# Row-tiled spread of the reciprocal deviations for paired groups, with a first-half semaphore, and a reordered PE stream in the expert loop

A Trainium2 kernel in raw Bass, reviewed for correctness before it was run.

## The reference

~~~python
import numpy as np
import jax
import jax.numpy as jnp
def _softmax(x, axis=-1):
    return jax.nn.softmax(x, axis=axis)
def _gelu(x):
    return jax.nn.gelu(x, approximate=True)
def _silu(x):
    return jax.nn.silu(x)
def _sigmoid(x):
    return jax.nn.sigmoid(x)
def _layernorm(x, axis=-1, eps=1e-05):
    m = jnp.mean(x, axis=axis, keepdims=True)
    v = jnp.var(x, axis=axis, keepdims=True)
    return (x - m) / jnp.sqrt(v + eps)
def _scatter_add(tgt, idx, src, axis=0):
    return tgt.at[idx].add(src)
def _segment_sum(src, seg, n):
    return jax.ops.segment_sum(src, seg, n)
kernel_name = 'mk_metaformer_d1_conv_nchw256_r4_142b62'
def setup_inputs(seed: int=0):
    np.random.seed(seed)
    _w = jnp.asarray
    def _rec_inputs():
        import jax
        import jax.numpy as jnp
        _gk = jax.random.key(seed)
        x = -0.0003929 + 0.9999 * jax.random.normal(jax.random.fold_in(_gk, 1), (16, 64, 32, 32), jnp.float32)
        return x
    x = _rec_inputs()
    def _L0_conv_setup():
        import jax, jax.numpy as jnp
        import numpy as np
        from jax import lax
        DN = ('NCHW', 'OHWI', 'NCHW')
        key = jax.random.key(seed)
        k1, k2 = jax.random.split(key)
        N, C_IN, H, W, C_OUT, K = (16, 64, 32, 32, 64, 3)
        x = jax.random.normal(k1, (N, C_IN, H, W), dtype=jnp.float32)
        stdv = 1.0 / np.sqrt(C_IN * K * K)
        weight = jax.random.uniform(k2, (C_OUT, K, K, C_IN), dtype=jnp.float32, minval=-stdv, maxval=stdv)
        return {'x': x, 'weight': weight}
    _L0_conv_all = _L0_conv_setup()
    _L0_conv_in = {k: v for k, v in _L0_conv_all.items() if k in ('weight',)}
    del _L0_conv_all
    def _L0_ffn_setup():
        import math
        import jax, jax.numpy as jnp
        import numpy as np
        CAPACITY_FACTOR = 1.25
        TOP_K = 2
        LN_EPS = 1e-05
        def _layer_norm(x, gamma, beta):
            mu = jnp.mean(x, axis=-1, keepdims=True)
            var = jnp.var(x, axis=-1, keepdims=True)
            return (x - mu) * jax.lax.rsqrt(var + LN_EPS) * gamma + beta
        key = jax.random.key(seed)
        ks = jax.random.split(key, 4)
        B, S, D, F, E = (8, 1024, 64, 128, 8)
        x = jax.random.normal(ks[0], (B, S, D), dtype=jnp.float32)
        Wr = jax.random.normal(ks[1], (D, E), dtype=jnp.float32) / np.sqrt(D)
        br = jnp.zeros((E,), jnp.float32)
        W1 = jax.random.normal(ks[2], (E, D, F), dtype=jnp.float32) / np.sqrt(D)
        b1 = jnp.zeros((E, F), jnp.float32)
        W2 = jax.random.normal(ks[3], (E, F, D), dtype=jnp.float32) / np.sqrt(F)
        b2 = jnp.zeros((E, D), jnp.float32)
        gamma = jnp.ones((D,), jnp.float32)
        beta = jnp.zeros((D,), jnp.float32)
        return {'x': x, 'Wr': Wr, 'br': br, 'W1': W1, 'b1': b1, 'W2': W2, 'b2': b2, 'gamma': gamma, 'beta': beta}
    _L0_ffn_all = _L0_ffn_setup()
    _L0_ffn_in = {k: v for k, v in _L0_ffn_all.items() if k in ('Wr', 'br', 'W1', 'b1', 'W2', 'b2', 'gamma', 'beta')}
    del _L0_ffn_all
    return {'x': x, 'L0_conv_weight': _L0_conv_in['weight'], 'L0_ffn_Wr': _L0_ffn_in['Wr'], 'L0_ffn_br': _L0_ffn_in['br'], 'L0_ffn_W1': _L0_ffn_in['W1'], 'L0_ffn_b1': _L0_ffn_in['b1'], 'L0_ffn_W2': _L0_ffn_in['W2'], 'L0_ffn_b2': _L0_ffn_in['b2'], 'L0_ffn_gamma': _L0_ffn_in['gamma'], 'L0_ffn_beta': _L0_ffn_in['beta']}
def reference(x, L0_conv_weight, L0_ffn_Wr, L0_ffn_br, L0_ffn_W1, L0_ffn_b1, L0_ffn_W2, L0_ffn_b2, L0_ffn_gamma, L0_ffn_beta):
    import jax
    import jax.numpy as jnp
    def _L0_conv_ref(x, weight):
        import jax, jax.numpy as jnp
        import numpy as np
        from jax import lax
        DN = ('NCHW', 'OHWI', 'NCHW')
        xb = jnp.sign(x)
        wb = jnp.sign(weight)
        conv_sum = lax.conv_general_dilated(xb, wb, window_strides=(1, 1), padding=[(1, 1), (1, 1)], dimension_numbers=DN)
        xpad = jnp.pad(xb, ((0, 0), (0, 0), (0, 0), (1, 1)))
        xprod = xpad[..., :-2] * xpad[..., 1:-1] * xpad[..., 2:]
        wprod = jnp.prod(wb, axis=2)[:, :, None, :]
        conv_prod = lax.conv_general_dilated(xprod, wprod, window_strides=(1, 1), padding=[(1, 1), (0, 0)], dimension_numbers=DN)
        return 0.5 * (conv_sum - conv_prod)
    def _L0_ffn_ref(x, Wr, br, W1, b1, W2, b2, gamma, beta):
        import math
        import jax, jax.numpy as jnp
        import numpy as np
        CAPACITY_FACTOR = 1.25
        TOP_K = 2
        LN_EPS = 1e-05
        def _layer_norm(x, gamma, beta):
            mu = jnp.mean(x, axis=-1, keepdims=True)
            var = jnp.var(x, axis=-1, keepdims=True)
            return (x - mu) * jax.lax.rsqrt(var + LN_EPS) * gamma + beta
        B, S, D = x.shape
        E = Wr.shape[1]
        N = B * S
        K = TOP_K
        logits = jnp.mean(x, axis=1) @ Wr + br
        routing_weights = jax.nn.softmax(logits, axis=-1)
        capacity = float(math.ceil(N * CAPACITY_FACTOR / E))
        expected_loads = routing_weights.sum(axis=0) * (N / B)
        scale = jnp.where(expected_loads > capacity, capacity / expected_loads, 1.0)
        routing_weights = jax.nn.softmax(routing_weights * scale, axis=-1)
        rw_tok = jnp.broadcast_to(routing_weights[:, None, :], (B, S, E)).reshape(N, E)
        top_w, top_i = jax.lax.top_k(rw_tok, K)
        top_w = jax.nn.softmax(top_w, axis=-1)
        xf = x.reshape(N, D)
        h = jax.nn.gelu(jnp.einsum('nd,edf->enf', xf, W1) + b1[:, None, :], approximate=False)
        y = jnp.einsum('enf,efd->end', h, W2) + b2[:, None, :]
        w_dense = jnp.zeros((N, E), x.dtype).at[jnp.arange(N)[:, None], top_i].add(top_w)
        out = jnp.einsum('ne,end->nd', w_dense, y).reshape(B, S, D)
        out = _layer_norm(out + x, gamma, beta)
        return out
    def _gn(v, G=32, eps=1e-05):
        B_, C_, H_, W_ = v.shape
        g = v.reshape(B_, G, C_ // G, H_, W_)
        m = jnp.mean(g, axis=(2, 3, 4), keepdims=True)
        s = jnp.var(g, axis=(2, 3, 4), keepdims=True)
        return ((g - m) / jnp.sqrt(s + eps)).reshape(v.shape)
    def _ln_c(v, eps=1e-06):
        m = jnp.mean(v, axis=1, keepdims=True)
        s = jnp.var(v, axis=1, keepdims=True)
        return (v - m) / jnp.sqrt(s + eps)
    def _ln_t(v, eps=1e-05):
        m = jnp.mean(v, axis=-1, keepdims=True)
        s = jnp.var(v, axis=-1, keepdims=True)
        return (v - m) / jnp.sqrt(s + eps)
    def _to_tokens(v):
        B_, C_, H_, W_ = v.shape
        return v.reshape(B_, C_, H_ * W_).transpose(0, 2, 1)
    def _from_tokens(t, like):
        B_, C_, H_, W_ = like.shape
        return t.transpose(0, 2, 1).reshape(B_, C_, H_, W_)
    x = x + _L0_conv_ref(_ln_c(x), L0_conv_weight)
    t = _to_tokens(x)
    t = t + _L0_ffn_ref(_ln_t(t), L0_ffn_Wr, L0_ffn_br, L0_ffn_W1, L0_ffn_b1, L0_ffn_W2, L0_ffn_b2, L0_ffn_gamma, L0_ffn_beta)
    x = _from_tokens(t, x)
    return x
_drawn_inputs = setup_inputs
def setup_inputs(seed=0):
    import zlib
    import numpy as np
    out = dict(_drawn_inputs(seed))
    spreads = {'L0_ffn_br': (0.0, 0.1),
     'L0_ffn_b1': (0.0, 0.8),
     'L0_ffn_b2': (0.0, 0.8),
     'L0_ffn_gamma': (1.0, 0.6),
     'L0_ffn_beta': (0.0, 0.8)}
    factors = {'L0_ffn_Wr': 8.0}
    for name, (base, spread) in spreads.items():
        noise = np.random.default_rng([zlib.crc32(name.encode()), seed]).standard_normal(out[name].shape)
        drawn = base * np.exp(spread * noise) if base else spread * noise
        out[name] = jnp.asarray(drawn.astype(out[name].dtype))
    for name, factor in factors.items():
        out[name] = (out[name] * factor).astype(out[name].dtype)
    return out
~~~

## The kernel before

This version passed the check below.

Parts that the change does not touch are left out, as marked.

~~~python
from contextlib import ExitStack
import numpy as np
import concourse.bass as bass
from concourse import mybir
N_IMG, CH, H, W = 16, 64, 32, 32
TOK = H * W
PAIRS = N_IMG // 2
EXPERTS, FFN = 8, 128
HALF = TOK // 2
ROWS_HALF = H // 2
PW = W + 2
PADDED = (H + 2) * PW
REGIONS = 2 * PADDED
QUARTER = TOK // 4
EPS_LN = 1e-5
CAPACITY = float(-(-N_IMG * TOK * 5 // (4 * EXPERTS)))
RSTD_SCALE = 128.0
C_CENTER, C_SUM, C_IOTA8, C_PART, C_EYE, C_ONES = 0, 128, 160, 168, 169, 185
C_LOAD = C_ONES + 128
C_EPS = C_LOAD + 16
C_ID32 = C_EPS + 1
C32 = C_ID32 + 128
C_NEGMEAN, C_SPREAD, C_ID16 = 0, 128, 640
C16 = C_ID16 + 64
GROUP = [(0, 1), (2, 3), (4, 5), (6, 7)]
GROUPS = len(GROUP)
GROUP += [(PAIRS + p,) for p in range(PAIRS)]
GROUP_OF = {n: g for g, members in enumerate(GROUP) for n in members}
ROOTED = tuple(range(GROUPS)) + (GROUPS + PAIRS - 1,)
SQ_SLOTS = 3
SQ_HALVES = (PAIRS - 1, 2 * PAIRS - 1)
SPREAD_BANK = (5, 5, 5, 0, 5, 2, 5, 2)
ASIDE = 3
DVE_EDGES = 3
FILL_START, FILL_CONV, FILL_SPREAD, FILL_ROUTE, FILL_LAST = 7, 4, (17, 3), (8, 3, 6, 1), (6, 12)
MAGIC = float(0x5F3759DF)
ZERO_OF = [0, 1, 1, 1, 2, 2, 2, 2]
def tokens_ready(p):
    return p + 1 - (p > ASIDE)
def squares_done(n, h):
    return n + 1 + sum(m < n for m in SQ_HALVES) + (n in SQ_HALVES and h == 1)
def constants():
# ... lines 43 to 56 left out
    for j in range(4):
        for b in (0, 1):
            for part in (0, 2):
                d[32 * j + part + b, C_SPREAD + 128 * j + 64 * b:C_SPREAD + 128 * j + 64 * b + 64] = 1 / RSTD_SCALE
    d[0:64, C_ID16:C_ID16 + 64] = np.eye(64)
    return c, d
def metaformer(nc, x, conv_w, Wr, br, W1, b1, W2, b2, gamma, beta, const32, const16, out):
    F32, F16, I32, F8 = mybir.dt.float32, mybir.dt.float16, mybir.dt.int32, mybir.dt.float8e4
    ALU, ACT, AX = mybir.AluOpType, mybir.ActivationFunctionType, mybir.AxisListType
    LO, HI = slice(0, 64), slice(64, 128)
    IMG = (LO, HI)
    x_pairs = x.rearrange("(q b) c h w -> q (b c) (h w)", b=2)
    out_pairs = out.rearrange("(q b) c h w -> q (b c) (h w)", b=2)
    with ExitStack() as ctx:
        def sb(name, shape, dt=F32):
            return ctx.enter_context(nc.sbuf_tensor(name, shape, dt))
        def sem(name):
            return ctx.enter_context(nc.semaphore(name))
# ... lines 75 to 88 left out
        rstd_s = sb("rstd_s", [128, 16, 32], F16)
        rstd_t = sb("rstd_t", [128, 2, HALF], F16)
        c32 = sb("c32", [128, C32])
        c16 = sb("c16", [128, C16], F16)
        cw = sb("cw", [64, 3, 3, 64])
        cws = sb("cws", [64, 3, 3, 64], F16)
# ... lines 95 to 130 left out
        ps = ctx.enter_context(nc.psum_tensor("ps", [128, 8, 512], F32))
# ... lines 132 to 146 left out
        s_c32 = sem("const32_loaded")
        s_c16c = sem("const16_loaded")
        s_id32 = sem("identity_loaded")
        s_cw = sem("conv_weights_loaded")
        s_w1 = sem("w1_loaded")
        s_w2 = sem("w2_loaded")
        s_w = sem("weights_loaded")
        s_zero = sem("zeroed")
        s_zero_v = sem("rstd_columns_zeroed")
        s_cw_sign = sem("conv_weight_signs")
        s_cw_prep = sem("conv_weight_steps")
        s_cw_ord = sem("conv_weights_ordered")
        s_cw_tr = sem("conv_weights_turned")
        s_cw_done = sem("conv_weights_ready")
        s_w1s_act = sem("w1_selected_by_act")
        s_w1s = [sem(f"w1_selected{p}") for p in range(PAIRS)]
        s_w2c = sem("w2_steps")
        s_cen = sem("centred")
        s_sign0 = sem("first_signs_done")
        s_sign = sem("signs_done")
        s_keep = sem("centred_kept")
        s_edge = sem("edge_products")
        s_prod0 = sem("first_products_done")
        s_prod = sem("products_done")
        s_stack = [sem(f"stacked{b}") for b in range(3)]
        s_conv = sem("conv_done")
        s_c16 = sem("conv16_done")
        s_cc = sem("conv_centred")
        s_xc = sem("residual_centred")
        s_sq = sem("squares_done")
        s_var = sem("variances_done")
        s_vt = sem("variances_turned")
        s_newton = sem("rstd_steps")
        s_root = sem("deviation_roots")
        s_high = sem("rstd_high_part")
        s_rt = sem("rstd_rows")
        s_sp = sem("rstd_spread")
        s_u = sem("tokens_done")
        s_ublk = sem("token_sums")
        s_route_pe = sem("route_products")
        s_route = {n: sem(n) for n in (
            "logits", "shift1", "weights1", "relief", "scaled", "shift2", "shift3", "top", "inverse",
            "diagonals", "offsets", "picks", "hot", "dense", "biases")}
        s_route_act = sem("route_scalar_steps")
        s_res = [sem(f"residual_done{p}") for p in range(PAIRS)]
        s_w2s = sem("w2_selected")
        s_up = sem("up_projected")
        s_gelu = sem("hidden_done")
        s_down = sem("down_projected")
        s_z = sem("mixture_centred")
        s_zr = sem("normalised")
        s_sp2 = sem("rstd_spread2")
        s_o = sem("output_done")
        s_dev = sem("deviation_kept")
        s_u_pool = sem("tokens_done_by_pool")
        s_usum = sem("tokens_summed")
        s_sum = sem("output_summed")
        s_beta = sem("beta_added")
        s_o_act = sem("output_copied")
        s_out = sem("output_stored")
        block = ctx.enter_context(nc.Block())
        def padded(ap):
            return ap.rearrange("q (r c) -> q r c", c=PW)
        def rows_of(p, region, h=None, shift=0):
            r0, r1 = (0, H) if h is None else (h * ROWS_HALF, (h + 1) * ROWS_HALF)
            grid = padded(signs[:, p, region * PADDED:(region + 1) * PADDED])
            return grid[:, 1 + r0:1 + r1, 1 + shift:1 + shift + W], edge[:, p % 2, r0:r1, :]
        def edge_product(engine, p, h=None):
            left, products = rows_of(p, 0, h, -1)
            right, _ = rows_of(p, 0, h, 1)
            return engine.tensor_tensor(out=products, in0=left, in1=right, op=ALU.mult)
        def sign_product(engine, p, h=None):
            middle, edges = rows_of(p, 0, h)
            products, _ = rows_of(p, 1, h)
            return engine.tensor_tensor(out=products, in0=edges, in1=middle, op=ALU.mult, saturate=False)
        @block.sync
        def _(sp):
            for h in range(2):
                at = slice(h * HALF, (h + 1) * HALF)
                sp.dma_start(xs[:, 0, at], x_pairs[0][:, at]).then_inc(s_x0[h], 16)
            for p in range(1, 4):
# ... lines 228 to 253 left out
            def stack_own(p, b, regions):
                at = slice(PADDED * regions[0], PADDED * (regions[-1] + 1))
                sp.dma_start(stack[IMG[b], p % 3, b, at], signs[IMG[b], p, at]).then_inc(s_stack[p % 3], 16)
            def stack_pair(p):
# ... lines 258 to 290 left out
            def store_half(p, h):
                at = slice(h * HALF, (h + 1) * HALF)
                sp.dma_start(out_pairs[p][:, at], xs[:, p, at]).then_inc(s_out, 16)
            sp.wait_ge(s_o_act, 1)
# ... lines 295 to 303 left out
        def _(pe):
            def centre(p, h):
# ... lines 306 to 317 left out
                nc.tensor.matmul(cen_ps[p][h], c32[:, C_CENTER:C_CENTER + 128],
                                 xs[:, p, h * HALF:(h + 1) * HALF], start=True, stop=True).then_inc(s_cen, 1)
            def turn_conv_weights():
                pe.wait_ge(s_cw_ord, 6)
# ... lines 322 to 324 left out
                for b in range(2):
                    for r in range(3):
                        for h in range(2):
                            mm = nc.tensor.transpose(tr[:, n, :], cwo[:, b, r, h, :, :].rearrange("o t i -> o (t i)"),
                                                     c16[0:64, C_ID16:C_ID16 + 64])
                            n += 1
                mm.then_inc(s_cw_tr, 1)
            def convolve(p, halves=(0, 1)):
                if 0 in halves:
# ... lines 334 to 336 left out
                for h in halves:
# ... lines 338 to 341 left out
                    for r in range(3):
                        for t in range(2):
                            for b in range(2):
                                rows = padded(stack[:, p % 3, b, t * PADDED:(t + 1) * PADDED])
                                at = ROWS_HALF * h + r
                                mm = nc.tensor.matmul(conv_ps[p][IMG[b], h, :], cwT[:, b, r, t, :],
                                                      rows[:, at:at + ROWS_HALF, t:t + W],
                                                      start=(r == 0 and t == 0), stop=(r == 2 and t == 1),
                                                      skip_group_check=True)
                    mm.then_inc(s_conv, 1)
            def centre_conv(p, h):
                pe.wait_ge(s_c16, 2 * p + h + 1)
                nc.tensor.matmul(conv_ps[p][:, h, :], c16[:, C_NEGMEAN:C_NEGMEAN + 128],
                                 conv16[:, p, h * HALF:(h + 1) * HALF], start=False, stop=True,
                                 skip_group_check=True).then_inc(s_cc, 1)
            def variances(g):
                pairs = len(GROUP[g])
                if g == 0:
                    pe.wait_ge(s_keep, 4)
                else:
                    pe.wait_ge(s_vt, g)
                if GROUPS < g < GROUPS + PAIRS - 1:
                    pe.wait_ge(s_zr, 2 * (g - GROUPS))
                run = pairs * QUARTER
                for j in range(4):
                    n, at = GROUP[g][j * run // TOK], j * run % TOK
                    pe.wait_ge(s_sq, squares_done(n, at // HALF))
                    runs = sq[:, n % SQ_SLOTS, at:at + run]
                    mm = nc.tensor.matmul(var_ps[32 * j:32 * j + 32, 0:run], c32[:, C_SUM:C_SUM + 32],
                                          runs, start=True, stop=True)
                mm.then_inc(s_var, 1)
            def spread(p):
                g = GROUP_OF[p]
                if p == GROUP[g][0]:
                    pe.wait_ge(s_rt, g + 1)
                if p == 0:
                    pe.wait_ge(s_keep, 2)
                elif p == 3:
                    pe.wait_ge(s_keep, PAIRS)
                elif p == 5:
                    pe.wait_ge(s_xc, 2 * (PAIRS - 1))
                else:
                    before = max(q for q in range(p) if SPREAD_BANK[q] == SPREAD_BANK[p])
                    pe.wait_ge(s_u, tokens_ready(before))
                for h in range(2):
                    if len(GROUP[g]) == 1:
                        for j in range(2):
                            q = 2 * h + j
                            mm = nc.tensor.matmul(spread_ps[p][:, h, j * QUARTER:(j + 1) * QUARTER],
                                                  c16[:, C_SPREAD + 128 * q:C_SPREAD + 128 * (q + 1)],
                                                  rstd_t[:, g % 2, 0:QUARTER], start=True, stop=True)
                    else:
                        q = 2 * (p - GROUP[g][0]) + h
                        mm = nc.tensor.matmul(spread_ps[p][:, h, :],
                                              c16[:, C_SPREAD + 128 * q:C_SPREAD + 128 * (q + 1)],
                                              rstd_t[:, g % 2, :], start=True, stop=True)
                mm.then_inc(s_sp, 1)
            def fill(n, bank=4):
                for i in range(n):
                    nc.tensor.matmul(ps[:, bank, :], zeros[:, 0:128], zeros[:], start=True, stop=True)
            pe.wait_ge(s_zero_v, 1)
            fill(FILL_START)
            for p in range(4):
                for h in range(2):
                    centre(p, h)
                if p == 0:
                    turn_conv_weights()
            fill(FILL_CONV, 2)
            for p in range(4):
                convolve(p)
                centre(p + 4, 0)
                centre_conv(p, 0)
                centre_conv(p, 1)
                centre(p + 4, 1)
                if p == 2:
                    variances(0)
                elif p == 3:
                    spread(0)
            convolve(4, (0,))
            spread(1)
            convolve(4, (1,))
            centre_conv(4, 0)
            variances(1)
            centre_conv(4, 1)
            convolve(5)
            centre_conv(5, 0)
            centre_conv(5, 1)
            convolve(6, (0,))
            variances(2)
            spread(2)
            spread(3)
            convolve(6, (1,))
            centre_conv(6, 0)
# ... lines 435 to 449 left out
            nc.tensor.matmul(early_ps[0:N_IMG, 0:8], ublk[:].rearrange("q b n -> q (b n)"), wr[:],
                             start=True, stop=True).then_inc(s_route_pe, 1)
            fill(FILL_ROUTE[1], 0)
            pe.wait_ge(s_route["weights1"], 1)
            nc.tensor.matmul(early_ps[0:N_IMG, 8:16], c32[0:N_IMG, C_LOAD:C_LOAD + N_IMG], weight[:, 0, :],
                             start=True, stop=True).then_inc(s_route_pe, 1)
            fill(FILL_ROUTE[2], 0)
            def picks_everywhere(i):
                pe.wait_ge(s_route["diagonals"], 2 - i)
                nc.tensor.matmul(picks_ps[i], c32[0:N_IMG, C_ONES:C_ONES + 128],
                                 diag[:, i, :, :].rearrange("q k n -> q (k n)"), start=True,
                                 stop=True).then_inc(s_route_pe, 1)
            picks_everywhere(1)
            fill(FILL_ROUTE[3], 0)
            def chosen_b1():
                pe.wait_ge(s_route["hot"], 1)
                nc.tensor.matmul(b1_ps, b1f[:], hot[:], start=True, stop=True).then_inc(s_route_pe, 1)
            def chosen_b2():
                pe.wait_ge(s_w2c, 2 * (EXPERTS + 1))
                pe.wait_ge(s_route["dense"], 2)
                for b in range(2):
                    mm = nc.tensor.matmul(b2_ps[IMG[b], :], b2f[:], wden[:, 0, b * PAIRS:(b + 1) * PAIRS],
                                          start=True, stop=True)
                mm.then_inc(s_route_pe, 1)
            def up(p, k):
                n = 2 * p + k
                if p == 0:
# ... lines 477 to 479 left out
                for h in range(2):
                    if n >= 1:
                        pe.wait_ge(s_gelu, 4 * (n - 1) + 2 * h + 2)
                    for b in range(2):
                        mm = nc.tensor.matmul(hid_ps[b][:, h, :], w1sel[IMG[b], k, p, :],
                                              us[IMG[b], p, h * HALF:(h + 1) * HALF], start=True, stop=True)
                    mm.then_inc(s_up, 1)
            def down(p, k, halves=(0, 1)):
                if 0 in halves:
# ... lines 489 to 491 left out
                for h in halves:
                    pe.wait_ge(s_gelu, 4 * (2 * p + k) + 2 * h + 2)
                    for b in range(2):
                        mm = nc.tensor.matmul(y_ps[IMG[b], h, :], w2sel[:, k, b, p, :],
                                              hid[:, k, b, h * HALF:(h + 1) * HALF],
                                              start=(k == 0), stop=(k == 1), skip_group_check=True)
                    mm.then_inc(s_down, 1)
            def spread_out(p, h):
                if h == 0:
                    pe.wait_ge(s_rt, GROUPS + p + 1)
                if p == 0 and h == 0:
                    pe.wait_ge(s_route["biases"], 2)
                if h == 0 and 1 <= p < PAIRS - 2:
                    pe.wait_ge(s_zr, 2 * p - 1)
                to = out_spread_ps(p, h)
                for j in range(2):
                    q = 2 * h + j
                    mm = nc.tensor.matmul(to[:, j * QUARTER:(j + 1) * QUARTER],
                                          c16[:, C_SPREAD + 128 * q:C_SPREAD + 128 * (q + 1)],
                                          rstd_t[:, (GROUPS + p) % 2, 0:QUARTER],
                                          start=True, stop=True)
                mm.then_inc(s_sp2, 1)
            def add_input(p, h):
                if (p, h) == (PAIRS - 2, 0):
                    pe.wait_ge(s_id32, 16)
                    pe.wait_ge(s_z, PAIRS + 1)
                pe.wait_ge(s_beta, p - (PAIRS - 2) + 1)
                nc.tensor.matmul(sum_ps[p, h], c32[:, C_ID32:C_ID32 + 128], xs[:, p, h * HALF:(h + 1) * HALF],
                                 start=True, stop=False, skip_group_check=True)
            def add_normalised(p, h):
                pe.wait_ge(s_zr, 2 * p + h + 1)
                nc.tensor.matmul(sum_ps[p, h], c32[:, C_ID32:C_ID32 + 128], us[:, p, h * HALF:(h + 1) * HALF],
                                 start=False, stop=True, skip_group_check=True).then_inc(s_sum, 1)
            chosen_b1()
            last = PAIRS - 1
            for p in range(PAIRS):
                up(p, 0)
                if p == 0:
                    picks_everywhere(0)
                    chosen_b2()
                else:
                    down(p - 1, 1)
                up(p, 1)
                if p >= 2:
                    spread_out(p - 2, 0)
                    spread_out(p - 2, 1)
                if p < last:
                    down(p, 0)
                if 1 <= p < last:
                    variances(GROUPS + p - 1)
            down(last, 0, (0,))
            variances(GROUPS + last - 1)
            down(last, 0, (1,))
            down(last, 1)
            fill(FILL_LAST[0], 0)
            variances(GROUPS + last)
            for h in range(2):
                spread_out(last - 1, h)
            add_input(last - 1, 0)
            add_input(last - 1, 1)
            add_input(last, 0)
            for h in range(2):
                spread_out(last, h)
            add_normalised(last - 1, 0)
            add_normalised(last - 1, 1)
            add_normalised(last, 0)
        @block.scalar
        def _(act):
            act.dma_start(c32[:, 0:C_ID32], const32[:, 0:C_ID32]).then_inc(s_c32, 16)
            act.dma_start(cw[:], conv_w).then_inc(s_cw, 16)
            act.dma_start(c16[:], const16).then_inc(s_c16c, 16)
            nc.scalar.preload_act_table(ACT.Sqrt)
            act.wait_ge(s_cw, 16)
            nc.scalar.activation(cws[:], cw[:], ACT.Sign).then_inc(s_cw_sign, 1)
            def centred_parts(p):
                if p != 3:
                    at = (0, 1) if p != 1 else (5, 6)
                    return [(slice(0, H), slice(0, TOK), ps[:, at[0]:at[1] + 1, :].rearrange("q h n -> q (h n)"))]
                return [(slice(h * ROWS_HALF, (h + 1) * ROWS_HALF), slice(h * HALF, (h + 1) * HALF), cen_ps[p][h])
                        for h in range(2)]
            def signs_of(p):
                act.wait_ge(s_zero, 1 + ZERO_OF[p])
                grid = padded(signs[:, p, 0:PADDED])[:, 1:1 + H, 1:1 + W]
                if p == 0:
                    for h in range(2):
                        act.wait_ge(s_cen, h + 1)
                        nc.scalar.activation(grid[:, h * ROWS_HALF:(h + 1) * ROWS_HALF, :],
                                             cen_ps[p][h].rearrange("q (r c) -> q r c", c=W), ACT.Sign,
                                             saturate=False).then_inc(s_sign0, 1)
                else:
                    act.wait_ge(s_cen, 2 * p + 2)
                    for rows, cols, centred in centred_parts(p):
                        sign = nc.scalar.activation(grid[:, rows, :], centred.rearrange("q (r c) -> q r c", c=W),
                                                    ACT.Sign, saturate=False)
                    sign.then_inc(s_sign, 1)
                for rows, cols, centred in centred_parts(p):
                    keep = nc.scalar.activation(us[:, p, cols], centred, ACT.Copy)
                keep.then_inc(s_keep, 1)
            def keep_conv(p, halves=(0, 1)):
                for h in halves:
                    act.wait_ge(s_conv, 2 * p + h + 1)
                    nc.scalar.activation(conv16[:, p, h * HALF:(h + 1) * HALF], conv_ps[p][:, h, :],
                                         ACT.Copy).then_inc(s_c16, 1)
            def square(n, h=None):
                if n < PAIRS:
                    act.wait_ge(s_xc, 2 * n + 2 - (h == 0))
                else:
                    act.wait_ge(s_z, n - PAIRS + (h or 0) + 1)
                if n >= SQ_SLOTS and not h:
                    act.wait_ge(s_var, GROUP_OF[n - SQ_SLOTS] + 1)
                at = slice(0, TOK) if h is None else slice(h * HALF, (h + 1) * HALF)
                nc.scalar.activation(sq[:, n % SQ_SLOTS, at], us[:, n % PAIRS, at], ACT.Square).then_inc(s_sq, 1)
            def keep_deviation():
                act.wait_ge(s_sp, ASIDE + 1)
                act.wait_ge(s_prod, PAIRS - 1)
                nc.scalar.activation(dev, spread_ps[ASIDE].rearrange("q h n -> q (h n)"), ACT.Copy)\
                    .then_inc(s_dev, 1)
            def root(g):
                run = len(GROUP[g]) * QUARTER
                act.wait_ge(s_vt, g + 1)
                nc.scalar.activation(deviation[:, 0:run // 32, :],
                                     var_t[:, 0:run].rearrange("q (a c) -> q a c", c=32)[:, :, 0:2], ACT.Sqrt,
                                     bias=c32[:, C_EPS:C_EPS + 1], scale=RSTD_SCALE ** -2).then_inc(s_root, 1)
            for p in range(4):
                signs_of(p)
            keep_conv(0)
            signs_of(4)
            square(0)
            keep_conv(1)
            signs_of(5)
            keep_conv(2, (0,))
            square(1)
            keep_conv(2, (1,))
            signs_of(6)
            root(0)
            square(2)
            keep_conv(3)
            signs_of(7)
            square(3)
            keep_conv(4)
            square(4)
            root(1)
            keep_conv(5)
            square(5)
            keep_conv(6, (0,))
            root(2)
            keep_deviation()
            keep_conv(6, (1,))
            keep_conv(7)
            square(6)
            for h in range(2):
                square(7, h)
            act.wait_ge(s_u_pool, 1)
            nc.scalar.activation(dev, us[:, ASIDE, :], ACT.Copy, accum_out=usum[:, ASIDE:ASIDE + 1]).then_inc(s_usum, 1)
            def centre_expert_weights():
                act.wait_ge(s_w2, 32)
                for e in range(EXPERTS):
                    nc.scalar.activation(w2j[:, e, :], w2f[:, e, :], ACT.Copy, scale=-1.0 / CH,
                                         accum_out=w2m[:, e:e + 1]).then_inc(s_w2c, 1)
                nc.scalar.activation(b2j[:], b2f[:], ACT.Copy, scale=-1.0 / CH, accum_out=b2m[:]).then_inc(s_w2c, 1)
                act.wait_ge(s_w2c, EXPERTS + 1)
                for e in range(EXPERTS):
                    nc.scalar.activation(w2f[:, e, :], w2f[:, e, :], ACT.Identity,
# ... lines 655 to 659 left out
            for n, (source, result, shift) in enumerate(((logit[:, 0, :], expo[:, 0, :], neg_top[:, 0:1]),
                                                         (logit[:, 1, :], expo[:, 1, :], neg_top[:, 1:2]),
                                                         (top_shifted[:], top_exp[:], 0.0))):
                act.wait_ge(s_route[f"shift{n + 1}"], 1)
                nc.scalar.activation(result, source, ACT.Exp, bias=shift,
                                     accum_out=total[:, n:n + 1]).then_inc(s_route_act, 1)
            nc.scalar.activation(warm[:], c32[:, C_ONES:C_ONES + 1], ACT.Gelu)
            act.wait_ge(s_w1, 32)
            act.wait_ge(s_route["offsets"], 1)
            for k in range(2):
                for b in range(2):
                    col = k * 16 + b * PAIRS
                    e = act.value_load(offs[0:1, 0, col:col + 1], min_val=0, max_val=(EXPERTS - 1) * FFN)
                    nc.scalar.activation(w1sel[IMG[b], k, 0, :],
                                         w1f[:].rearrange("q e f -> q (e f)")[IMG[b], bass.ds(e, FFN)],
                                         ACT.Copy).then_inc(s_w1s_act, 1)
            def gelu(p, k, h):
                for b in range(2):
                    act.wait_ge(s_up, 2 * (2 * p + k) + h + 1)
                    if p == 0 and k == 0 and h == 0:
                        act.wait_ge(s_route["biases"], 1)
                    if p >= 1:
                        act.wait_ge(s_down, 4 * (p - 1) + 2 * k + h + 1)
                    col = k * 16 + b * PAIRS + p
                    nc.scalar.activation(hid[:, k, b, h * HALF:(h + 1) * HALF], hid_ps[b][:, h, :], ACT.Gelu,
                                         bias=b1sel[:, col:col + 1]).then_inc(s_gelu, 1)
            for p in range(PAIRS):
# ... lines 687 to 692 left out
                if p >= PAIRS - 2:
                    act.wait_ge(s_res[p], 16)
                    nc.scalar.activation(xs[:, p, :], xs[:, p, :], ACT.Identity, bias=bet[:]).then_inc(s_beta, 1)
            nc.scalar.preload_act_table(ACT.Sqrt)
# ... lines 697 to 699 left out
            for n, (p, h) in enumerate(((PAIRS - 2, 0), (PAIRS - 2, 1), (PAIRS - 1, 0))):
                act.wait_ge(s_sum, n + 1)
                nc.scalar.activation(xs[:, p, h * HALF:(h + 1) * HALF], sum_ps[p, h], ACT.Copy).then_inc(s_o_act, 1)
        @block.gpsimd
        def _(pool):
# ... lines 705 to 722 left out
            pool.wait_ge(s_dev, 1)
            nc.gpsimd.tensor_tensor(out=us[:, ASIDE, :], in0=us[:, ASIDE, :], in1=dev,
                                    op=ALU.mult).then_inc(s_u_pool, 1)
            table = w2f[:].rearrange("q e d -> q (e d)")
# ... lines 727 to 741 left out
        def _(dve):
# ... lines 743 to 769 left out
                steps[0] += 1
                i.then_inc(s_newton, 1)
                dve.wait_ge(s_newton, steps[0])
            def views(g):
                return (stat[:, i, 0:8 * len(GROUP[g]), :] for i in range(4))
            def estimate(g):
                V, run = nc.vector, len(GROUP[g]) * QUARTER
                v, y, a, b = views(g)
                dve.wait_ge(s_var, g + 1)
                V.transpose(var_t[:, 0:run], var_ps[:, 0:run]).then_inc(s_vt, 1)
                dve.wait_ge(s_vt, g + 1)
                step(V.tensor_scalar(v, var_t[:, 0:run].rearrange("q (a c) -> q a c", c=32)[:, :, 0:2],
                                     RSTD_SCALE ** -2, EPS_LN * RSTD_SCALE ** -2, ALU.mult, ALU.add))
                if g in ROOTED:
                    return
                step(V.tensor_scalar(y.bitcast(I32), v.bitcast(I32), -0.5, MAGIC, ALU.mult, ALU.add))
                step(V.tensor_tensor(out=a, in0=y, in1=y, op=ALU.mult))
                step(V.tensor_tensor(out=a, in0=a, in1=v, op=ALU.mult))
                step(V.tensor_scalar(b, a, 0.375, -1.25, ALU.mult, ALU.add))
                step(V.tensor_tensor(out=b, in0=b, in1=a, op=ALU.mult))
                step(V.scalar_tensor_tensor(out=y, in0=b, scalar=1.875, in1=y, op0=ALU.add, op1=ALU.mult))
            def refine(g):
                V, n = nc.vector, 8 * len(GROUP[g])
                v, y, a, b = views(g)
                if g in ROOTED:
                    dve.wait_ge(s_root, ROOTED.index(g) + 1)
                    step(V.reciprocal(y, deviation[:, 0:n, :]))
                step(V.tensor_tensor(out=a, in0=y, in1=y, op=ALU.mult))
                step(V.scalar_tensor_tensor(out=a, in0=a, scalar=-0.5, in1=v, op0=ALU.mult, op1=ALU.mult))
                if g == 0:
                    dve.wait_ge(s_zero_v, 2)
                V.scalar_tensor_tensor(out=rstd_s[:, 0:n, 0:2], in0=a, scalar=1.5, in1=y, op0=ALU.add,
                                       op1=ALU.mult).then_inc(s_high, 1)
                step(V.scalar_tensor_tensor(out=b, in0=a, scalar=1.5, in1=y, op0=ALU.add, op1=ALU.mult))
                dve.wait_ge(s_high, g + 1)
                step(V.tensor_tensor(out=rstd_s[:, 0:n, 2:4], in0=b, in1=rstd_s[:, 0:n, 0:2], op=ALU.subtract))
                if 2 <= g <= GROUPS + 1:
                    dve.wait_ge(s_sp, GROUP[g - 2][-1] + 1)
                elif g > GROUPS + 1:
                    dve.wait_ge(s_sp2, 2 * (g - 1 - GROUPS))
                V.transpose(rstd_t[:, g % 2, 0:32 * n],
                            rstd_s[:, 0:n, :].rearrange("q a c -> q (a c)")).then_inc(s_rt, 1)
            def inverse_deviations(g):
                estimate(g)
                refine(g)
            def residual(p):
                for h in range(2):
                    half = us[:, p, h * HALF:(h + 1) * HALF]
                    dve.wait_ge(s_cc, 2 * p + h + 1)
                    nc.vector.tensor_tensor(out=half, in0=half, in1=conv_ps[p][:, h, :], op=ALU.add).then_inc(s_xc, 1)
            def tokens(p):
                dve.wait_ge(s_sp, p + 1)
                nc.vector.scalar_tensor_tensor(out=us[:, p, :], in0=us[:, p, :], scalar=1.0,
                                               in1=spread_ps[p].rearrange("q h n -> q (h n)"), op0=ALU.mult, op1=ALU.mult,
                                               accum_out=usum[:, p:p + 1]).then_inc(s_u, 1)
            order_conv_weights()
            for h in range(2):
                dve.wait_ge(s_sign0, h + 1)
                edge_product(nc.vector, 0, h).then_inc(s_edge, 1)
                dve.wait_ge(s_edge, h + 1)
                sign_product(nc.vector, 0, h).then_inc(s_prod0, 1)
            dve.wait_ge(s_cw_tr, 1)
            nc.vector.tensor_copy(cwT[:].rearrange("q b r t o -> q (b r t o)"),
                                  early_ps[:, 0:384].bitcast(F16)).then_inc(s_cw_done, 1)
            for p in range(1, DVE_EDGES + 1):
                edges(p)
            for p in range(4):
                residual(p)
                if p == 2:
                    inverse_deviations(0)
            tokens(0)
            tokens(1)
            residual(4)
            estimate(1)
            residual(5)
            refine(1)
            estimate(2)
            tokens(2)
            residual(6)
            refine(2)
            residual(7)
            tokens(4)
            inverse_deviations(3)
            for p in range(5, PAIRS):
                tokens(p)
            dve.wait_ge(s_u, PAIRS - 1)
            dve.wait_ge(s_usum, 1)
            dve.wait_ge(s_ublk, 1)
            nc.vector.tensor_copy(ublk[LO, 0, :], usum[LO, :]).then_inc(s_ublk, 1)
            nc.vector.tensor_copy(ublk[HI, 1, :], usum[HI, :]).then_inc(s_ublk, 1)
            V = nc.vector
# ... lines 861 to 864 left out
            then("logits", V.scalar_tensor_tensor(out=logit[:, 0, :], in0=early_ps[0:16, 0:8], scalar=1.0 / TOK,
                                                  in1=brs[:], op0=ALU.mult, op1=ALU.add))
            V.tensor_reduce(neg_top[:, 0:1], logit[:, 0, :], AX.X, ALU.max, negate=True).then_inc(s_route["shift1"], 1)
            dve.wait_ge(s_route_act, 1)
            then("inverse", V.reciprocal(inverse[:, 0:1], total[:, 0:1]), 1)
# ... lines 870 to 873 left out
            then("scaled", V.scalar_tensor_tensor(out=logit[:, 1, :], in0=relief[:], scalar=1.0, in1=weight[:, 0, :],
                                                  op0=ALU.min, op1=ALU.mult))
            V.tensor_reduce(neg_top[:, 1:2], logit[:, 1, :], AX.X, ALU.max, negate=True).then_inc(s_route["shift2"], 1)
            dve.wait_ge(s_route_act, 2)
            V.max(top8[:], expo[:, 1, :]).then_inc(s_route["top"], 1)
# ... lines 879 to 912 left out
            def mixture(p, h=None):
                at = slice(0, TOK) if h is None else slice(h * HALF, (h + 1) * HALF)
                dve.wait_ge(s_down, 4 * p + 4 - (h == 0))
                nc.vector.scalar_tensor_tensor(out=us[:, p, at], in0=y_ps.rearrange("q h n -> q (h n)")[:, at],
# ... lines 917 to 924 left out
            def output(p, h=None):
                at = slice(0, TOK) if h is None else slice(h * HALF, (h + 1) * HALF)
                dve.wait_ge(s_zr, 2 * p + 2)
                dve.wait_ge(s_res[p], 16)
# ... lines 929 to 955 left out
_INS = ["x", "L0_conv_weight", "L0_ffn_Wr", "L0_ffn_br", "L0_ffn_W1", "L0_ffn_b1", "L0_ffn_W2", "L0_ffn_b2",
        "L0_ffn_gamma", "L0_ffn_beta"]
def kernel(**inputs):
# ... lines 959 to 962 left out
    arrays, args = {}, []
    c32, c16 = constants()
    for name, a in [(n, np.ascontiguousarray(inputs[n])) for n in _INS] + [("const32", c32), ("const16", c16)]:
        arrays[f"in_{name}"] = a
        args.append(nc.dram_tensor(f"in_{name}", a.shape, _mybir.dt.from_np(a.dtype), kind="ExternalInput").ap())
    args.append(nc.dram_tensor("out_0", (N_IMG, CH, H, W), _mybir.dt.float32, kind="ExternalOutput").ap())
# ... lines 969 to 971 left out
~~~

## The change

The spread of the reciprocal deviations now contracts over only the 32 partitions that hold non-zero coefficients, so the two halves of a pair sit in different row groups of the array and can overlap. Because two tiles are then in flight, the first half gets its own semaphore, `s_sp_half`, and every consumer of the spread waits for both halves. In the expert loop the output spread of pair `p - 2` is issued before the second up-projection of pair `p`. The normalisation on VectorE can then start earlier, while PE would otherwise wait for the Gelu.

~~~diff
--- before.py
+++ after.py
@@ -180,8 +180,9 @@
         s_root = sem("deviation_roots")
         s_high = sem("rstd_high_part")
         s_rt = sem("rstd_rows")
         s_sp = sem("rstd_spread")
+        s_sp_half = sem("rstd_spread_first_half")
         s_u = sem("tokens_done")
         s_ublk = sem("token_sums")
         s_route_pe = sem("route_products")
         s_route = {n: sem(n) for n in (
@@ -391,11 +392,14 @@
                                                   c16[:, C_SPREAD + 128 * q:C_SPREAD + 128 * (q + 1)],
                                                   rstd_t[:, g % 2, 0:QUARTER], start=True, stop=True)
                     else:
                         q = 2 * (p - GROUP[g][0]) + h
+                        rows = slice(32 * q, 32 * q + 32)
                         mm = nc.tensor.matmul(spread_ps[p][:, h, :],
-                                              c16[:, C_SPREAD + 128 * q:C_SPREAD + 128 * (q + 1)],
-                                              rstd_t[:, g % 2, :], start=True, stop=True)
+                                              c16[rows, C_SPREAD + 128 * q:C_SPREAD + 128 * (q + 1)],
+                                              rstd_t[rows, g % 2, :], start=True, stop=True)
+                    if h == 0:
+                        mm.then_inc(s_sp_half, 1)
                 mm.then_inc(s_sp, 1)
             def fill(n, bank=4):
                 for i in range(n):
                     nc.tensor.matmul(ps[:, bank, :], zeros[:, 0:128], zeros[:], start=True, stop=True)
@@ -530,12 +534,12 @@
                     picks_everywhere(0)
                     chosen_b2()
                 else:
                     down(p - 1, 1)
-                up(p, 1)
                 if p >= 2:
                     spread_out(p - 2, 0)
                     spread_out(p - 2, 1)
+                up(p, 1)
                 if p < last:
                     down(p, 0)
                 if 1 <= p < last:
                     variances(GROUPS + p - 1)
@@ -601,8 +605,9 @@
                     act.wait_ge(s_var, GROUP_OF[n - SQ_SLOTS] + 1)
                 at = slice(0, TOK) if h is None else slice(h * HALF, (h + 1) * HALF)
                 nc.scalar.activation(sq[:, n % SQ_SLOTS, at], us[:, n % PAIRS, at], ACT.Square).then_inc(s_sq, 1)
             def keep_deviation():
+                act.wait_ge(s_sp_half, ASIDE + 1)
                 act.wait_ge(s_sp, ASIDE + 1)
                 act.wait_ge(s_prod, PAIRS - 1)
                 nc.scalar.activation(dev, spread_ps[ASIDE].rearrange("q h n -> q (h n)"), ACT.Copy)\
                     .then_inc(s_dev, 1)
@@ -803,8 +808,9 @@
                 step(V.scalar_tensor_tensor(out=b, in0=a, scalar=1.5, in1=y, op0=ALU.add, op1=ALU.mult))
                 dve.wait_ge(s_high, g + 1)
                 step(V.tensor_tensor(out=rstd_s[:, 0:n, 2:4], in0=b, in1=rstd_s[:, 0:n, 0:2], op=ALU.subtract))
                 if 2 <= g <= GROUPS + 1:
+                    dve.wait_ge(s_sp_half, GROUP[g - 2][-1] + 1)
                     dve.wait_ge(s_sp, GROUP[g - 2][-1] + 1)
                 elif g > GROUPS + 1:
                     dve.wait_ge(s_sp2, 2 * (g - 1 - GROUPS))
                 V.transpose(rstd_t[:, g % 2, 0:32 * n],
@@ -817,8 +823,9 @@
                     half = us[:, p, h * HALF:(h + 1) * HALF]
                     dve.wait_ge(s_cc, 2 * p + h + 1)
                     nc.vector.tensor_tensor(out=half, in0=half, in1=conv_ps[p][:, h, :], op=ALU.add).then_inc(s_xc, 1)
             def tokens(p):
+                dve.wait_ge(s_sp_half, p + 1)
                 dve.wait_ge(s_sp, p + 1)
                 nc.vector.scalar_tensor_tensor(out=us[:, p, :], in0=us[:, p, :], scalar=1.0,
                                                in1=spread_ps[p].rearrange("q h n -> q (h n)"), op0=ALU.mult, op1=ALU.mult,
                                                accum_out=usum[:, p:p + 1]).then_inc(s_u, 1)
~~~

## The check

The check is the build for the chip, then a run in the instruction-level simulator with its race detector on. The run must end, and the outputs must be finite and agree with the reference within bounds. The ways it can end:

A. it passes
B. a data race: two accesses to the same memory (SBUF, PSUM or DRAM) that nothing orders, a PSUM bank conflict among them
C. a semaphore race: a wait that different increments can meet, or an increment or clear that is not ordered with a wait and can change what the wait sees
D. deadlock or hang: instructions wait on each other for ever, whether the build finds the cycle, the simulator stops, or the run times out
E. NaN or inf turns up in an output or on the way
F. wrong values: finite, but they differ from the reference by more than the check allows
G. a read of memory that was never written or still holds another tile's data, or an access out of bounds
H. the build refuses the kernel: no space, an operand or instruction that the hardware rules do not allow, or a check of the builder such as low-precision accumulation
I. the chip stops the program with an error

## The review, before the run

**Numerics of the 32-row contraction.** `constants()` writes block j only at rows `32 * j + part + b` with part in {0, 2} and b in {0, 1}, which are rows 32j to 32j+3. For a paired group `q = 2 * (p - GROUP[g][0]) + h` runs 0..3, and `rows = slice(32 * q, 32 * q + 32)` holds every non-zero coefficient of block q. The dropped rows contributed zero. `variances` uses the same numbering: run j of 512 tokens goes to partitions 32j. All of pairs 0..7 lie in two-member groups, so `spread` always takes this branch. The values do not change.

**Legality.** Operands are [32,128] and [32,512] fp16 at the same start partition, and the output is one full fp32 bank. Start partitions are 0, 32, 64 and 96. The Trainium skill's TensorE page gives 0/32/64/96 as row tiles and measures four K=32 tiles. `up` already relies on an inferred row tile at 64, `picks_everywhere` on K=16 with M=128, and `variances` on an output at partition 96. Only stationary operands at 32 and 96 are new.

**Two row tiles in one bank.** The two halves write different banks. `spread(2)` and `spread(3)` are adjacent, but `SPREAD_BANK` puts them at 5 and 0. Every other reuse waits: p=1 for `tokens_ready(0)`=1, p=2 for 2, p=4 for 3, p=6 for 4, p=7 for 5. No two row tiles meet in a bank without a consumer between them.

**Completion of the first half.** `tokens`, `keep_deviation` and `refine` are the visible consumers of `s_sp`, and each now waits on both semaphores. Each semaphore gets one increment per pair, eight in all. `refine` needs 2, 4, 6, 8 for g = 2..5; `tokens(p)` needs p+1; `keep_deviation` needs 4. The h=0 matmul carries `s_sp_half` and the h=1 matmul carries `s_sp`, so no instruction has two increments.

**Semaphore order across tiles.** If tiles completed out of order, `spread(3)` could satisfy the wait for `spread(2)`. The skill's TensorE page says matmuls start and end in program order. The version that passed already depends on that: `up` increments `s_up` only on the b=1 row tile, yet `gelu` reads `hid_ps[0]`. `convolve` does the same with column tiles.

**Moved `spread_out(p - 2)`: deadlock.**
- It waits for `s_rt >= GROUPS + p - 1`. That needs `variances(GROUPS + p - 2)`, issued at the end of PE iteration p-1, with its squares already behind it.
- The matching `refine` waits at most for `s_sp2 >= 2 * (p - 3)`, meaning spreads 0..p-4, which are earlier.
- `s_zr >= 2 * (p - 2) - 1` is weaker than the `s_zr >= 2 * (g - GROUPS)` that `variances` already passed.
- If VectorE places `mixture(p - 1)` first, that needs `down(p - 1, 1)`, which is still ahead of the moved call.
- `mixture(p)` needs iteration p+1, so the old order already excluded it. Only `up(p, 1)` was crossed, and it feeds `gelu(p, 1)`. No visible VectorE wait on this path depends on that.

**Moved `spread_out`: memory.** The old position ran while `hid_ps` held fresh results and `y_ps` awaited the mixture, so its banks must be separate from both. The bank shared with `var_ps` is protected by `s_rt` and by the `s_zr` wait in `variances`; neither depended on the Gelu wait inside `up(p, 1)`. The two special cases, pairs 6 and 7, are called outside the loop and are untouched. The order of `s_sp2` increments is unchanged.

**Uninitialised reads.** The 32 rows are a subset of what was read before, and the zeroed columns are still guarded by `s_zero_v`.

Least trust goes to the row tiles at 32 and 96: whether the builder infers them, and whether the race detector orders increments across them.

A 0.77, B 0.05, C 0.04, D 0.04, E 0.01, F 0.02, G 0.01, H 0.05, I 0.01

Forecast: A.

## The result

The version passed the check. It also gave the right result on a Trainium2 chip.

## An earlier try

An earlier version of this change failed with a data race:

~~~text
PsumBankConflict: PSUM bank conflict (core 0): PE WRITE(ps) and the earlier PE WRITE(ps) both use PSUM bank 7, partitions 0-31, and nothing orders them: the earlier instruction is PE instruction #369 and engine PE is only synchronized with PE instructions through #360. PSUM collision: two Tensor Engine matmuls from different row tiles (stationary operands at SBUF partitions 0 and 32, tiling mode 32x128) write the same PSUM bank quadrant (partitions 0-127 and 0-127) without ordering. The PE array runs different row tiles of one tiling mode concurrently; on trn2 this is NRT error 1004 (PSUM_COLLISION) at 4 or more fp32 columns per matmul and silently wrong sums at 1-2 columns. Order the two with a semaphore wait, or put them on different banks. (neuron-cc's scheduler fences such pairs, in a pass concourse does not run; Tile serializes the accesses to each PSUM bank.)
Prior Instruction I-1038 :  PE Matmult wait:S[biases]>=2 out=[dt.float32@ps_set+3584:[[4096, 128], [1, 256]]] in=[dt.float16@rstd_t_set:[[1024, 32], [1, 256]], dt.float16@c16_set+128:[[704, 32], [1, 128]]] start_tensor_calc=True stop_tensor_calc=True tile_size=(32, 128) tile_position=(0, 0) 
[cut]
~~~

From that version to this one:

~~~diff
--- before.py
+++ after.py
@@ -175,18 +175,19 @@
         s_xc = sem("residual_centred")
         s_sq = sem("squares_done")
         s_var = sem("variances_done")
         s_vt = sem("variances_turned")
         s_newton = sem("rstd_steps")
         s_root = sem("deviation_roots")
         s_high = sem("rstd_high_part")
         s_rt = sem("rstd_rows")
         s_sp = sem("rstd_spread")
+        s_sp_half = sem("rstd_spread_first_half")
         s_u = sem("tokens_done")
         s_ublk = sem("token_sums")
         s_route_pe = sem("route_products")
         s_route = {n: sem(n) for n in (
             "logits", "shift1", "weights1", "relief", "scaled", "shift2", "shift3", "top", "inverse",
             "diagonals", "offsets", "picks", "hot", "dense", "biases")}
         s_route_act = sem("route_scalar_steps")
         s_res = [sem(f"residual_done{p}") for p in range(PAIRS)]
         s_w2s = sem("w2_selected")
@@ -381,28 +382,29 @@
                 elif p == 5:
                     pe.wait_ge(s_xc, 2 * (PAIRS - 1))
                 else:
                     before = max(q for q in range(p) if SPREAD_BANK[q] == SPREAD_BANK[p])
                     pe.wait_ge(s_u, tokens_ready(before))
                 for h in range(2):
                     if len(GROUP[g]) == 1:
                         for j in range(2):
                             q = 2 * h + j
-                            rows = slice(32 * q, 32 * q + 32)
                             mm = nc.tensor.matmul(spread_ps[p][:, h, j * QUARTER:(j + 1) * QUARTER],
-                                                  c16[rows, C_SPREAD + 128 * q:C_SPREAD + 128 * (q + 1)],
-                                                  rstd_t[rows, g % 2, 0:QUARTER], start=True, stop=True)
+                                                  c16[:, C_SPREAD + 128 * q:C_SPREAD + 128 * (q + 1)],
+                                                  rstd_t[:, g % 2, 0:QUARTER], start=True, stop=True)
                     else:
                         q = 2 * (p - GROUP[g][0]) + h
                         rows = slice(32 * q, 32 * q + 32)
                         mm = nc.tensor.matmul(spread_ps[p][:, h, :],
                                               c16[rows, C_SPREAD + 128 * q:C_SPREAD + 128 * (q + 1)],
                                               rstd_t[rows, g % 2, :], start=True, stop=True)
+                    if h == 0:
+                        mm.then_inc(s_sp_half, 1)
                 mm.then_inc(s_sp, 1)
             def fill(n, bank=4):
                 for i in range(n):
                     nc.tensor.matmul(ps[:, bank, :], zeros[:, 0:128], zeros[:], start=True, stop=True)
             pe.wait_ge(s_zero_v, 1)
             fill(FILL_START)
             for p in range(4):
                 for h in range(2):
                     centre(p, h)
@@ -502,22 +504,21 @@
                 if h == 0:
                     pe.wait_ge(s_rt, GROUPS + p + 1)
                 if p == 0 and h == 0:
                     pe.wait_ge(s_route["biases"], 2)
                 if h == 0 and 1 <= p < PAIRS - 2:
                     pe.wait_ge(s_zr, 2 * p - 1)
                 to = out_spread_ps(p, h)
                 for j in range(2):
                     q = 2 * h + j
-                    rows = slice(32 * q, 32 * q + 32)
                     mm = nc.tensor.matmul(to[:, j * QUARTER:(j + 1) * QUARTER],
-                                          c16[rows, C_SPREAD + 128 * q:C_SPREAD + 128 * (q + 1)],
-                                          rstd_t[rows, (GROUPS + p) % 2, 0:QUARTER],
+                                          c16[:, C_SPREAD + 128 * q:C_SPREAD + 128 * (q + 1)],
+                                          rstd_t[:, (GROUPS + p) % 2, 0:QUARTER],
                                           start=True, stop=True)
                 mm.then_inc(s_sp2, 1)
             def add_input(p, h):
                 if (p, h) == (PAIRS - 2, 0):
                     pe.wait_ge(s_id32, 16)
                     pe.wait_ge(s_z, PAIRS + 1)
                 pe.wait_ge(s_beta, p - (PAIRS - 2) + 1)
                 nc.tensor.matmul(sum_ps[p, h], c32[:, C_ID32:C_ID32 + 128], xs[:, p, h * HALF:(h + 1) * HALF],
                                  start=True, stop=False, skip_group_check=True)
@@ -528,22 +529,22 @@
             chosen_b1()
             last = PAIRS - 1
             for p in range(PAIRS):
                 up(p, 0)
                 if p == 0:
                     picks_everywhere(0)
                     chosen_b2()
                 else:
                     down(p - 1, 1)
-                up(p, 1)
                 if p >= 2:
                     spread_out(p - 2, 0)
                     spread_out(p - 2, 1)
+                up(p, 1)
                 if p < last:
                     down(p, 0)
                 if 1 <= p < last:
                     variances(GROUPS + p - 1)
             down(last, 0, (0,))
             variances(GROUPS + last - 1)
             down(last, 0, (1,))
             down(last, 1)
             fill(FILL_LAST[0], 0)
@@ -599,18 +600,19 @@
                 if n < PAIRS:
                     act.wait_ge(s_xc, 2 * n + 2 - (h == 0))
                 else:
                     act.wait_ge(s_z, n - PAIRS + (h or 0) + 1)
                 if n >= SQ_SLOTS and not h:
                     act.wait_ge(s_var, GROUP_OF[n - SQ_SLOTS] + 1)
                 at = slice(0, TOK) if h is None else slice(h * HALF, (h + 1) * HALF)
                 nc.scalar.activation(sq[:, n % SQ_SLOTS, at], us[:, n % PAIRS, at], ACT.Square).then_inc(s_sq, 1)
             def keep_deviation():
+                act.wait_ge(s_sp_half, ASIDE + 1)
                 act.wait_ge(s_sp, ASIDE + 1)
                 act.wait_ge(s_prod, PAIRS - 1)
                 nc.scalar.activation(dev, spread_ps[ASIDE].rearrange("q h n -> q (h n)"), ACT.Copy)\
                     .then_inc(s_dev, 1)
             def root(g):
                 run = len(GROUP[g]) * QUARTER
                 act.wait_ge(s_vt, g + 1)
                 nc.scalar.activation(deviation[:, 0:run // 32, :],
                                      var_t[:, 0:run].rearrange("q (a c) -> q a c", c=32)[:, :, 0:2], ACT.Sqrt,
@@ -801,32 +803,34 @@
                 step(V.scalar_tensor_tensor(out=a, in0=a, scalar=-0.5, in1=v, op0=ALU.mult, op1=ALU.mult))
                 if g == 0:
                     dve.wait_ge(s_zero_v, 2)
                 V.scalar_tensor_tensor(out=rstd_s[:, 0:n, 0:2], in0=a, scalar=1.5, in1=y, op0=ALU.add,
                                        op1=ALU.mult).then_inc(s_high, 1)
                 step(V.scalar_tensor_tensor(out=b, in0=a, scalar=1.5, in1=y, op0=ALU.add, op1=ALU.mult))
                 dve.wait_ge(s_high, g + 1)
                 step(V.tensor_tensor(out=rstd_s[:, 0:n, 2:4], in0=b, in1=rstd_s[:, 0:n, 0:2], op=ALU.subtract))
                 if 2 <= g <= GROUPS + 1:
+                    dve.wait_ge(s_sp_half, GROUP[g - 2][-1] + 1)
                     dve.wait_ge(s_sp, GROUP[g - 2][-1] + 1)
                 elif g > GROUPS + 1:
                     dve.wait_ge(s_sp2, 2 * (g - 1 - GROUPS))
                 V.transpose(rstd_t[:, g % 2, 0:32 * n],
                             rstd_s[:, 0:n, :].rearrange("q a c -> q (a c)")).then_inc(s_rt, 1)
             def inverse_deviations(g):
                 estimate(g)
                 refine(g)
             def residual(p):
                 for h in range(2):
                     half = us[:, p, h * HALF:(h + 1) * HALF]
                     dve.wait_ge(s_cc, 2 * p + h + 1)
                     nc.vector.tensor_tensor(out=half, in0=half, in1=conv_ps[p][:, h, :], op=ALU.add).then_inc(s_xc, 1)
             def tokens(p):
+                dve.wait_ge(s_sp_half, p + 1)
                 dve.wait_ge(s_sp, p + 1)
                 nc.vector.scalar_tensor_tensor(out=us[:, p, :], in0=us[:, p, :], scalar=1.0,
                                                in1=spread_ps[p].rearrange("q h n -> q (h n)"), op0=ALU.mult, op1=ALU.mult,
                                                accum_out=usum[:, p:p + 1]).then_inc(s_u, 1)
             order_conv_weights()
             for h in range(2):
                 dve.wait_ge(s_sign0, h + 1)
                 edge_product(nc.vector, 0, h).then_inc(s_edge, 1)
                 dve.wait_ge(s_edge, h + 1)
~~~

## Which parts matter

Each of these was run through the same check:

- the change without its part at lines 395 to 397 (from `mm = nc.tensor.matmul(spread_ps[p][:, h, :],`) of the kernel before: deadlocked ("DeadlockException: Deadlock detected! / simulate(): machine quiescent with 37 timeline(s) still parked — deadlock: /   core 0 I-114: parked on SemWait { wait: SyncWait { sync_type: semaphore, id: 144, ant_name: Some("conv_done"), wait_mode: sem_ge_imm, wait_value: Some(10), wait_reg: None }, receive_overhead_ns: 0 }")
- the change without its part at lines 807 to 821 (from `dve.wait_ge(s_sp, GROUP[g - 2][-1] + 1)`) of the kernel before: passed the check

## Why

**Row tiles and PSUM banks.** This is the riskiest place, and the earlier try decides it. That try also cut `spread_out` to 32 rows. There the loop over `j` writes `to[:, j * QUARTER:(j + 1) * QUARTER]`, the two 256-column halves of one bank, with `q = 2 * h + j`. For p=0, h=0 the row tiles start at partitions 0 and 32. The checker stopped there: "both use PSUM bank 7", "different row tiles (stationary operands at SBUF partitions 0 and 32, tiling mode 32x128)".

The present version goes back to `c16[:, ...]` and `rstd_t[:, ...]` in `spread_out`, and in the one-pair branch of `spread`, which no trip takes. The new 32-row slices remain only where one matmul fills `spread_ps[p][:, h, :]`. That is 512 fp32, one bank per half, so the two tiles of a pair do not share a bank.

**The same bank across pairs.** `SPREAD_BANK` gives 5 for pairs 0, 1, 2, 4 and 6, and 2 for pairs 5 and 7. Pair 0 uses q=0,1 and pair 1 uses q=2,3, so different row tiles do return to one bank. `pe.wait_ge(s_u, tokens_ready(before))` orders them: 1, 2, 3, 4 and 5 for pairs 1, 2, 4, 6 and 7. Each count needs a `tokens` call that first waited for `s_sp`. Pairs 2 and 3 are issued back to back, but at bank indices 5 and 0. Dropping a wait of this kind, or giving pairs 2 and 3 one bank, may bring a report like that of the earlier try, or one against VectorE's read of the bank (not run).

**The contraction.** `constants()` fills block q of the spread matrix only at rows 32q to 32q+3, and the slice is `32 * q` to `32 * q + 32`. The dropped products were zeros. A slice from another q would have read zero coefficients and given wrong values (not run).

**The new semaphore.** The part at lines 395 to 397 carries the only `mm.then_inc(s_sp_half, 1)`. With that part left out and the waits kept, the program deadlocked.
- On VectorE, `tokens(0)` waits for `s_sp_half` to reach 1 and never increments `s_u`.
- On PE, `spread(1)` stands after `convolve(4, (0,))` and before `convolve(4, (1,))`. It waits for `s_u >= 1`, so the later convolution is never issued.
- On ScalarE, `keep_conv(4)` with h=1 waits for `conv_done` at 2·4+1+1 = 10, and on SP `stack_pair(7)` waits for it at 2·(7-2) = 10, the value in the message.

With the part present there are eight increments, and the largest wait is 8.

That run says nothing about whether 32 rows or 128 matter, because the increment went away with the row slices.

**Are the extra waits needed?** With the part at lines 807 to 821 left out, `refine` and `tokens` wait only for `s_sp`, which sits on the h=1 matmul. That passed. For these VectorE consumers the check therefore accepts an increment on the later row tile as covering the earlier one. This agrees with the Trainium skill's page "TensorE: Matmul & The Clock Gate", which says matmuls start and end in program order. The wait in `keep_deviation` was kept in that run, so its need is not settled.

**The moved `spread_out`.** At trip p it needs `s_rt >= GROUPS + p - 1`. The variances behind that were issued at the end of trip p-1, and the only call crossed, `up(p, 1)`, does not feed them. Had the call gone above `down(p - 1, 1)`, any VectorE order with `mixture(p - 1)` ahead of the `refine` that this `s_rt` wait counts would have closed a cycle (not run). The move was not tested alone, and the lines that set the VectorE order and the bank definitions are not printed. The pass of the whole version and that of the run without lines 807 to 821 cover it, each together with other parts.

## On a chip

The Trainium skill's page "PSUM — Partial Sum Buffer" says two row tiles meeting in one bank and quadrant raise error 1004 or give silently wrong sums, and that depends on real overlap in time, so a simulator pass rests on its detector modelling that rule. Here the chip also gave the right result; how many runs were made, and whether the row tiles truly overlapped in them, is not shown.

## The review in hindsight

The review was right, and the deciding step was "The two halves write different banks", followed by the count of waits for each return of `spread` to a bank. That is the rule the earlier try broke inside `spread_out`, and the review tested it on every return of `spread` itself to a spread bank.

The matching of `s_sp_half` increments to waits was also right. The deadlock with the increment left out shows those waits do block.

One inference stopped short. Under "Completion of the first half" the review treats waiting on both semaphores as the protection. Under "Semaphore order across tiles" it states that matmuls end in program order, and that `up` and `convolve` already rely on a single increment on the last tile. Together these mean `s_sp` alone should cover the VectorE consumers. The run without the waits in `refine` and `tokens` confirmed it as far as the check goes.

The doubts it kept, whether the builder accepts tiles at 32 and 96 and whether increments across tiles count as ordered, were fair and are closed, as far as the check goes, by the pass and by the run without the waits in `refine` and `tokens`.

## What to carry to other kernels

When a matmul's contraction is cut to a 32-row slice, it becomes a row tile that can run beside its neighbours. List every pair of different row tiles of one tiling mode that write the same PSUM bank quadrant, and find a wait or an explicit drain between them, give them separate banks, or go back to the 128-row operands, as `spread_out` does here. Two column ranges of one bank are not separate. When a semaphore is added, check that the increment and all its waits travel together, because a wait left without its increment stalls engines far from it.
